# Ordering of the tensor engine's end-of-round transposes against the vector engine's run-end queries in a three-round GNN kernel

A Trainium2 kernel in raw Bass, reviewed for correctness before it was run.

## The reference

~~~python
import numpy as np
import jax
import jax.numpy as jnp
def _softmax(x, axis=-1):
    return jax.nn.softmax(x, axis=axis)
def _gelu(x):
    return jax.nn.gelu(x, approximate=True)
def _silu(x):
    return jax.nn.silu(x)
def _sigmoid(x):
    return jax.nn.sigmoid(x)
def _layernorm(x, axis=-1, eps=1e-05):
    m = jnp.mean(x, axis=axis, keepdims=True)
    v = jnp.var(x, axis=axis, keepdims=True)
    return (x - m) / jnp.sqrt(v + eps)
def _scatter_add(tgt, idx, src, axis=0):
    return tgt.at[idx].add(src)
def _segment_sum(src, seg, n):
    return jax.ops.segment_sum(src, seg, n)
kernel_name = 'mk_gnn_resnorm_d2_gnn_r16_6e7d3a'
def setup_inputs(seed: int=0):
    np.random.seed(seed)
    _w = jnp.asarray
    def _rec_inputs():
        import jax
        import jax.numpy as jnp
        _gk = jax.random.key(seed)
        x = -0.0006008 + 1.001 * jax.random.normal(jax.random.fold_in(_gk, 1), (6250, 256), jnp.float32)
        src = jax.random.randint(jax.random.fold_in(_gk, 2), (100000,), 0, 6250, jnp.int32)
        dst = jnp.minimum((6250 * jax.random.uniform(jax.random.fold_in(_gk, 3), (100000,)) ** 2.0).astype(jnp.int32), 99999)
        _o = jnp.argsort(dst, stable=True)
        src = src[_o]
        dst = dst[_o]
        edge_attr_64 = -9.77346e-05 + 0.999888 * jax.random.normal(jax.random.fold_in(_gk, 12), (100000, 64), jnp.float32)
        return (x, src, dst, edge_attr_64)
    x, src, dst, edge_attr_64 = _rec_inputs()
    def _L0_gnn_setup():
        import jax, jax.numpy as jnp
        import numpy as np
        N_NODES = 625
        N_EDGES = 20000
        D = 256
        key = jax.random.key(seed)
        k1, k2, k3, k4, k5 = jax.random.split(key, 5)
        x = jax.random.normal(k1, (N_NODES, D), dtype=jnp.float32)
        src = jax.random.randint(k2, (N_EDGES,), 0, N_NODES, dtype=jnp.int32)
        dst = jax.random.randint(k3, (N_EDGES,), 0, N_NODES, dtype=jnp.int32)
        s = 1.0 / np.sqrt(D)
        theta_w = jax.random.uniform(k4, (D, D), jnp.float32, -s, s)
        theta_b = jnp.zeros((D,), jnp.float32)
        phi_w = jax.random.uniform(k5, (D, D), jnp.float32, -s, s)
        phi_b = jnp.zeros((D,), jnp.float32)
        return {'x': x, 'src': src, 'dst': dst, 'theta_w': theta_w, 'theta_b': theta_b, 'phi_w': phi_w, 'phi_b': phi_b}
    _L0_gnn_all = _L0_gnn_setup()
    _L0_gnn_in = {k: v for k, v in _L0_gnn_all.items() if k in ('theta_w', 'theta_b', 'phi_w', 'phi_b')}
    del _L0_gnn_all
    def _L1_gnn_setup():
        import jax, jax.numpy as jnp
        import numpy as np
        N_NODES = 3125
        N_EDGES = 50000
        FEAT = 256
        EDIM = 64
        OUT = 256
        key = jax.random.key(seed)
        ks = jax.random.split(key, 12)
        s_in = 1.0 / np.sqrt(FEAT)
        s_u = 1.0 / np.sqrt(OUT + EDIM)
        s_ro = 1.0 / np.sqrt(OUT)
        return {'x': jax.random.normal(ks[0], (N_NODES, FEAT), jnp.float32), 'he': jax.random.normal(ks[1], (N_EDGES, EDIM), jnp.float32), 'src': jax.random.randint(ks[2], (N_EDGES,), 0, N_NODES, jnp.int32), 'dst': jax.random.randint(ks[3], (N_EDGES,), 0, N_NODES, jnp.int32), 'W_in': jax.random.normal(ks[4], (FEAT, OUT), jnp.float32) * s_in, 'b_in': jnp.zeros((OUT,), jnp.float32), 'W_u0': jax.random.normal(ks[5], (OUT + EDIM, OUT), jnp.float32) * s_u, 'b_u0': jnp.zeros((OUT,), jnp.float32), 'W_u1': jax.random.normal(ks[6], (OUT + EDIM, OUT), jnp.float32) * s_u, 'b_u1': jnp.zeros((OUT,), jnp.float32), 'W_ro': jax.random.normal(ks[7], (OUT, OUT), jnp.float32) * s_ro, 'b_ro': jnp.zeros((OUT,), jnp.float32)}
    _L1_gnn_all = _L1_gnn_setup()
    _L1_gnn_in = {k: v for k, v in _L1_gnn_all.items() if k in ('W_in', 'b_in', 'W_u0', 'b_u0', 'W_u1', 'b_u1', 'W_ro', 'b_ro')}
    del _L1_gnn_all
    return {'x': x, 'src': src, 'dst': dst, 'edge_attr_64': edge_attr_64, 'L0_gnn_theta_w': _L0_gnn_in['theta_w'], 'L0_gnn_theta_b': _L0_gnn_in['theta_b'], 'L0_gnn_phi_w': _L0_gnn_in['phi_w'], 'L0_gnn_phi_b': _L0_gnn_in['phi_b'], 'L1_gnn_W_in': _L1_gnn_in['W_in'], 'L1_gnn_b_in': _L1_gnn_in['b_in'], 'L1_gnn_W_u0': _L1_gnn_in['W_u0'], 'L1_gnn_b_u0': _L1_gnn_in['b_u0'], 'L1_gnn_W_u1': _L1_gnn_in['W_u1'], 'L1_gnn_b_u1': _L1_gnn_in['b_u1'], 'L1_gnn_W_ro': _L1_gnn_in['W_ro'], 'L1_gnn_b_ro': _L1_gnn_in['b_ro']}
def reference(x, src, dst, edge_attr_64, L0_gnn_theta_w, L0_gnn_theta_b, L0_gnn_phi_w, L0_gnn_phi_b, L1_gnn_W_in, L1_gnn_b_in, L1_gnn_W_u0, L1_gnn_b_u0, L1_gnn_W_u1, L1_gnn_b_u1, L1_gnn_W_ro, L1_gnn_b_ro):
    import jax
    import jax.numpy as jnp
    def _L0_gnn_ref(x, src, dst, theta_w, theta_b, phi_w, phi_b):
        import jax, jax.numpy as jnp
        import numpy as np
        N_NODES = 625
        N_EDGES = 20000
        D = 256
        x_src = x[src]
        x_dst = x[dst]
        theta_x = (x_dst - x_src) @ theta_w.T + theta_b
        phi_x = x_src @ phi_w.T + phi_b
        e = jax.nn.relu(theta_x + phi_x)
        out = jax.ops.segment_max(e, dst, num_segments=x.shape[0])
        return jnp.where(jnp.isfinite(out), out, 0.0)
    def _L1_gnn_ref(x, he, src, dst, W_in, b_in, W_u0, b_u0, W_u1, b_u1, W_ro, b_ro):
        import jax, jax.numpy as jnp
        import numpy as np
        N_NODES = 3125
        N_EDGES = 50000
        FEAT = 256
        EDIM = 64
        OUT = 256
        n = x.shape[0]
        hv = x @ W_in + b_in
        deg = jax.ops.segment_sum(jnp.ones_like(dst, jnp.float32), dst, num_segments=n)
        has_in = (deg > 0)[:, None]
        for W, b in ((W_u0, b_u0), (W_u1, b_u1)):
            m = jnp.concatenate([hv[src], he], axis=-1)
            m = jax.nn.relu(m @ W + b)
            msg = jax.ops.segment_max(m, dst, num_segments=n)
            hv = jnp.where(has_in, msg + hv, hv)
        return jax.nn.relu(hv @ W_ro + b_ro)
    x = _layernorm(x + _L0_gnn_ref(x, src, dst, L0_gnn_theta_w, L0_gnn_theta_b, L0_gnn_phi_w, L0_gnn_phi_b), axis=-1)
    x = _layernorm(x + _L1_gnn_ref(x, edge_attr_64, src, dst, L1_gnn_W_in, L1_gnn_b_in, L1_gnn_W_u0, L1_gnn_b_u0, L1_gnn_W_u1, L1_gnn_b_u1, L1_gnn_W_ro, L1_gnn_b_ro), axis=-1)
    return x
_drawn_inputs = setup_inputs
def setup_inputs(seed=0):
    import zlib
    import numpy as np
    out = dict(_drawn_inputs(seed))
    spreads = {'L0_gnn_theta_b': (0.0, 0.1),
     'L0_gnn_phi_b': (0.0, 0.1),
     'L1_gnn_b_in': (0.0, 0.1),
     'L1_gnn_b_u0': (0.0, 0.1),
     'L1_gnn_b_u1': (0.0, 0.338),
     'L1_gnn_b_ro': (0.0, 0.315)}
    factors = {}
    for name, (base, spread) in spreads.items():
        noise = np.random.default_rng([zlib.crc32(name.encode()), seed]).standard_normal(out[name].shape)
        drawn = base * np.exp(spread * noise) if base else spread * noise
        out[name] = jnp.asarray(drawn.astype(out[name].dtype))
    for name, factor in factors.items():
        out[name] = (out[name] * factor).astype(out[name].dtype)
    return out
~~~

## The kernel before

This version failed with a data race:

~~~text
PsumBankConflict: PSUM bank conflict (core 0): PE WRITE(side_ps) and the earlier DVE READ(side_ps) both use PSUM bank 4, partitions 0-31, and nothing orders them: the earlier instruction is DVE instruction #1468 and engine PE is only synchronized with DVE instructions through #1467. Two engines may not access one 2048-byte PSUM bank within the same 32-partition quadrant at the same time, reads included and whether or not their bytes overlap (here partitions 0-127 on DVE and 0-127 on PE): the bank is one single-ported RAM per partition and the hardware does not arbitrate. On trn2 the NEFF runs to completion and NRT reports TRAINIUM_NC_ERROR_TYPE_PSUM_COLLISION (NRT_EXEC_COMPLETED_WITH_ERR, code 1004), a colliding read can return corrupted data and a colliding Activation or DVE write is mostly dropped; measured for every pairing of a PE write, an Activation read or write and a DVE read or write in one block, clean across quadrants and across banks. Order the two with a semaphore wait, or put them on different banks. (neuron-cc's scheduler fences such pairs, in a pass concourse does not run; Tile serializes the accesses to each PSUM bank.)
[cut]
~~~

~~~python
import concourse.bass as bass
from concourse import mybir
from concourse.alu_op_type import AluOpType as ALU
from contextlib import ExitStack
P = 128
NODES, EDGES, D, ED = 6250, 100000, 256, 64
KH = D // P
BODY = 16
TURNS = -(-EDGES // (P * BODY))
STEPS = TURNS * BODY
SLOTS = P * STEPS
CH = 4
NCH = BODY // CH
PAIRS = BODY // 2
BANKS = 4
HALF = BODY // 2
TILES = -(-NODES // P)
GT = 7
GROUPS = TILES // GT
NPAD = TILES * P
ROUNDS = 3
EPS = 1e-5
LOWEST = -3.0e38
FAR = 1 << 20
NONE_LOW, NONE_ZERO, SPARE = SLOTS, SLOTS + 1, SLOTS + 2
QSTEPS = 12
NORM_STEPS = 3 * GT + 2
CONV, IN, NEXT0, NEXT1, OUT = range(5)
assert GROUPS * GT == TILES and TURNS == TILES
def gnn_kernel(nc, a):
    f32, bf16, i32 = mybir.dt.float32, mybir.dt.bfloat16, mybir.dt.int32
    ACT = mybir.ActivationFunctionType
    tables = [nc.dram_tensor(f"table{r}", [NPAD, D], f32, kind="Internal").ap() for r in range(ROUNDS)]
    runs = nc.dram_tensor("runs", [SPARE + P, D], f32, kind="Internal").ap()
    runs_by_part = runs[0:SLOTS, :].rearrange("(p t) f -> p t f", p=P)
    x1T = nc.dram_tensor("x1T", [P, TILES * D], f32, kind="Internal").ap()
    halves = lambda w: w.rearrange("(h k) o -> k h o", h=KH)
    ctx = ExitStack()
    with ctx:
        def sb(name, shape, dt=f32):
            return ctx.enter_context(nc.sbuf_tensor(name, shape, dt))
        def sem(name):
            return ctx.enter_context(nc.semaphore(name))
        x_sb = sb("x_sb", [P, TILES, D])
        hv_sb = sb("hv_sb", [P, TILES, D])
        gath = sb("gath", [P, BODY, D])
        hist = sb("hist", [P, BODY, D])
        he_sb = sb("he_sb", [P, NCH, CH // 2 * P])
        src_sb = sb("src_sb", [P, STEPS], i32)
        dst_i = sb("dst_i", [P, STEPS], i32)
        dst_f = sb("dst_f", [P, STEPS + 1])
        keep = sb("keep", [P, STEPS])
        lift = sb("lift", [P, STEPS])
        idx_ring = sb("idx_ring", [P, BODY], i32)
        end_low = sb("end_low", [P, TILES], i32)
        end_zero = sb("end_zero", [P, TILES], i32)
        fix_from = sb("fix_from", [P, 1], i32)
        fix_to = sb("fix_to", [P, 1], i32)
        fix_rows = sb("fix_rows", [P, D])
        fix_T = sb("fix_T", [P, KH, P])
        lastrow = sb("lastrow", [P, P])
        lastrow_i = sb("lastrow_i", [P, P], i32)
        joins = sb("joins", [P, P])
        joins_lift = sb("joins_lift", [P, P])
        w_theta = sb("w_theta", [P, KH, D])
        w_phi = sb("w_phi", [P, KH, D])
        w_diff = sb("w_diff", [P, KH, D])
        w_in = sb("w_in", [P, KH, D])
        w_inT = sb("w_inT", [P, KH, D])
        w_n0 = sb("w_n0", [P, KH, D])
        w_in_n0 = sb("w_in_n0", [P, KH, D])
        w_n1 = sb("w_n1", [P, KH, D])
        w_ro = sb("w_ro", [P, KH, D])
        w_e = [sb(f"w_e{r}", [P, 2 * D]) for r in range(2)]
        b_in_col = sb("b_in_col", [P, KH])
        b_in_cols = sb("b_in_cols", [P, KH, P])
        b_full = sb("b_full", [P, 5, D])
        b_add = sb("b_add", [P, D])
        b_parts = sb("b_parts", [P, 5, D], bf16)
        rest = sb("rest", [P, 5, D])
        part = [sb(f"part{n}", [P, 5, D], bf16) for n in range(3)]
        row_is = sb("row_is", [P, 3])
        ones_bf = sb("ones_bf", [P, P], bf16)
        none_rows = sb("none_rows", [1, 2 * D])
        ident = sb("ident", [P, P])
        col_no = sb("col_no", [P, P])
        part_no = sb("part_no", [P, 1])
        node_no = sb("node_no", [P, 1])
        bounds = sb("bounds", [P, 2])
        next_i = sb("next_i", [P, 2], i32)
        next_f = sb("next_f", [P, 2])
        onehot = sb("onehot", [P, P])
        above = sb("above", [P, P])
        junk = sb("junk", [P, STEPS])
        counts = sb("counts", [P, 3])
        found = sb("found", [P, 4])
        at_end = sb("at_end", [P, 4])
        back_T = sb("back_T", [P, D])
        stats = sb("stats", [P, GT, nc.vector.BN_STATS_DIM])
        mv = sb("mv", [P, GT, nc.vector.BN_AGGR_DIM])
        std = sb("std", [P, GT])
        rstd = sb("rstd", [P, GT])
        shift = sb("shift", [P, GT])
        eps_col = sb("eps_col", [P, 1])
        work = [gath[:, k, :] for k in range(GT)]
        xT_ring = [gath[:, GT + k, :] for k in range(GT)]
        turned = [hist[:, k, :] for k in range(GT)]
        staged = [hist[:, GT + k, :] for k in range(GT)]
        assert 2 * GT < BODY
        edge_ps = ctx.enter_context(nc.psum_tensor("edge_ps", [P, BANKS, 2 * D], f32))
        side_ps = ctx.enter_context(nc.psum_tensor("side_ps", [P, 4, 2 * D], f32))
        product_ps = [edge_ps[:, k // 2, (k % 2) * D:(k % 2 + 1) * D] for k in range(GT)]
        turned_ps = [side_ps[:, k // 2, (k % 2) * D:(k % 2 + 1) * D] for k in range(GT)]
        tile_pairs = [(k, min(k + 2, GT)) for k in range(0, GT, 2)]
        pair_end = [min(k - k % 2 + 2, GT) for k in range(GT)]
        query_ps = side_ps[:, 0:2, :].rearrange("p b f -> p (b f)")
        back_ps = side_ps[:, 2, 0:D]
        cleared = sem("cleared")
        conv_loaded = sem("conv_loaded")
        w_loaded = sem("w_loaded")
        x_loaded = sem("x_loaded")
        none_written = sem("none_written")
        consts_made = sem("consts_made")
        setup_step = sem("setup_step")
        weights_mult = sem("weights_mult")
        xT_landed = [sem(f"xT_landed{k}") for k in range(GT)]
        staged_written = sem("staged_written")
        waits_met = sem("waits_met")
        idx_ready = sem("idx_ready")
        gathered = [sem(f"gathered{c}") for c in range(NCH)]
        he_loaded = [sem(f"he_loaded{c}") for c in range(NCH)]
        pair_summed = sem("pair_summed")
        state_done = sem("state_done")
        stored = [sem(f"stored{h}") for h in range(2)]
        query = sem("query")
        dst_rows = sem("dst_rows")
        back_loaded = sem("back_loaded")
        back_product = sem("back_product")
        back_kept = sem("back_kept")
        fix_turned = sem("fix_turned")
        fix_scanned = sem("fix_scanned")
        fix_back = sem("fix_back")
        fix_read = sem("fix_read")
        fix_joined = sem("fix_joined")
        fix_written = sem("fix_written")
        row_landed = [sem(f"row_landed{k}") for k in range(GT)]
        tile_made = sem("tile_made")
        norm_step = sem("norm_step")
        std_ready = sem("std_ready")
        normed = sem("normed")
        x1_kept = sem("x1_kept")
        x1T_written = sem("x1T_written")
        tile_turned = sem("tile_turned")
        turned_out = sem("turned_out")
        product = sem("product")
        product_out = sem("product_out")
        conv_loads = [(w_theta[:, :, :], halves(a["theta_wT"])), (w_phi[:, :, :], halves(a["phi_wT"]))]
        weight_loads = [
            (src_sb[:, :], a["src"]), (dst_i[:, :], a["dst"]),
            (next_i[0:P - 1, 0:1], a["dst"][1:P, 0:1]), (next_i[0:P - 1, 1:2], a["dst"][1:P, STEPS - 1:STEPS]),
            (lastrow_i[:, :], a["dst_last"].partition_broadcast(P)),
            (w_inT[:, :, :], halves(a["W_inT"])), (w_n0[:, :, :], halves(a["W_u0"][0:D, :])),
            (b_in_col[:, :], a["b_in"].rearrange("(h k) -> k h", h=KH)),
            (rest[:, CONV, :], a["theta_b"].partition_broadcast(P)), (b_add[:, :], a["phi_b"].partition_broadcast(P)),
            (rest[:, NEXT0, :], a["b_u0"].partition_broadcast(P)),
            (b_full[:, IN, :], a["b_in"].partition_broadcast(P)),
            (b_full[:, NEXT1, :], a["b_u1"].partition_broadcast(P)),
            (b_full[:, OUT, :], a["b_ro"].partition_broadcast(P)),
            (w_in[:, :, :], halves(a["W_in"])), (w_n1[:, :, :], halves(a["W_u1"][0:D, :])),
            (w_ro[:, :, :], halves(a["W_ro"])),
        ] + [(w_e[r][ED * s:ED * (s + 1), D * s:D * (s + 1)], a[f"W_u{r}"][D:D + ED, :])
             for r in range(2) for s in range(2)]
        CLEARS = 3
        setup_at = {}
        def of_tile(t, g, k):
            return t[:, bass.ds(g * GT + k, 1), :].rearrange("p a f -> p (a f)")
        def of_group(t, g):
            return t[:, bass.ds(g * GT, GT), :]
        def wait_turnable(eng, r, g, k):
            if r == 0:
                eng.wait_ge(normed, g * GT + k + 1)
            else:
                eng.wait_ge(tile_made, (r - 1) * TILES + g * GT + k + 1)
        block = ctx.enter_context(nc.Block())
        @block.vector
        def _(dve):
            done = [0]
            V = nc.vector
            def after():
                dve.wait_ge(setup_step, done[0])
            def step(ins):
                ins.then_inc(setup_step, 1)
                done[0] += 1
            dve.sem_inc(state_done, 2 * BANKS)
            dve.sem_inc(query, 1)
            dve.sem_inc(back_kept, 1)
            V.memset(next_i[:, :], FAR).then_inc(cleared, 1)
            V.memset(w_e[0][:, :], 0.0).then_inc(cleared, 1)
            V.memset(w_e[1][:, :], 0.0).then_inc(cleared, 1)
            step(V.memset(none_rows[:, 0:D], LOWEST))
            step(V.memset(none_rows[:, D:], 0.0))
            setup_at["none rows"] = done[0]
            dve.wait_ge(conv_loaded, 16 * len(conv_loads))
            step(V.tensor_tensor(w_diff[:, :, :], w_phi[:, :, :], w_theta[:, :, :], ALU.subtract))
            setup_at["conv weights"] = done[0]
            step(V.memset(hist[:, BODY - 1, :], 0.0))
            step(V.memset(ones_bf[:, :], 1.0))
            step(V.memset(eps_col[:, :], EPS))
            dve.wait_ge(consts_made, 2)
            step(V.tensor_scalar(ident[:, :], col_no[:, :], part_no[:, 0:1], None, ALU.is_equal))
            for n in range(3):
                step(V.tensor_scalar(row_is[:, n:n + 1], part_no[:, :], float(n), None, ALU.is_equal))
            dve.wait_ge(w_loaded, 16 * len(weight_loads))
            for h in range(KH):
                step(V.tensor_copy(b_in_cols[:, h, :], b_in_col[:, h:h + 1].to_broadcast([P, P])))
            setup_at["b_in columns"] = done[0]
            step(V.tensor_copy(dst_f[:, 0:STEPS], dst_i[:, :]))
            step(V.tensor_scalar(dst_f[:, STEPS:], part_no[:, :], float(STEPS), None, ALU.mult))
            step(V.tensor_copy(next_f[:, :], next_i[:, :]))
            step(V.tensor_copy(lastrow[:, :], lastrow_i[:, :]))
            step(V.memset(keep[:, 0:1], 0.0))
            step(V.memset(joins[:, 0:1], 0.0))
            after()
            step(V.tensor_tensor(keep[:, 1:], dst_f[:, 1:STEPS], dst_f[:, 0:STEPS - 1], ALU.is_equal))
            step(V.tensor_tensor(joins[:, 1:], lastrow[:, 1:], lastrow[:, 0:P - 1], ALU.is_equal))
            step(V.tensor_copy(bounds[:, 0:1], dst_f[:, 0:1]))
            step(V.tensor_copy(bounds[:, 1:2], next_f[:, 0:1]))
            after()
            step(V.memset(bounds[0:1, 0:1], 0.0))
            step(V.tensor_scalar(lift[:, :], keep[:, :], 1.0, -LOWEST, ALU.subtract, ALU.mult))
            step(V.tensor_scalar(joins_lift[:, :], joins[:, :], 1.0, -LOWEST, ALU.subtract, ALU.mult))
            step(V.tensor_copy(node_no[:, :], part_no[:, :]))
            after()
            def pick_rows(q, along):
                dve.wait_ge(query, QSTEPS * q + 1)
                V.tensor_scalar(above[:, :], along, bounds[:, 0:1], None, ALU.is_ge).then_inc(query, 1)
                dve.wait_ge(query, QSTEPS * q + 2)
                V.scalar_tensor_tensor(onehot[:, :], along, bounds[:, 1:2], above[:, :], ALU.is_lt,
                                       ALU.mult).then_inc(query, 1)
            def find_ends(q, nodes, at_low, at_zero, by):
                dve.wait_ge(dst_rows, q + 1)
                n = [QSTEPS * q + 3]
                def then(ins):
                    ins.then_inc(query, 1)
                    n[0] += 1
                def earlier():
                    dve.wait_ge(query, n[0])
                then(V.tensor_scalar(junk[:, :], query_ps[:, 0:STEPS], nodes, 0.0, ALU.is_le, ALU.add,
                                     accum_out=counts[:, 0:1]))
                earlier()
                then(V.tensor_scalar(junk[:, :], query_ps[:, 0:STEPS], nodes, 0.0, ALU.is_lt, ALU.add,
                                     accum_out=counts[:, 1:2]))
                then(V.tensor_scalar(counts[:, 2:3], counts[:, 0:1], query_ps[:, STEPS:STEPS + 1], -1.0, ALU.add, ALU.add))
                earlier()
                then(V.tensor_tensor(found[:, 0:1], counts[:, 0:1], counts[:, 1:2], ALU.is_gt))
                for m, (none, at) in enumerate(((NONE_LOW, at_low), (NONE_ZERO, at_zero))):
                    then(V.tensor_scalar(found[:, 1 + m:2 + m], counts[:, 2:3], float(none), None, ALU.subtract))
                earlier()
                for m, (none, at) in enumerate(((NONE_LOW, at_low), (NONE_ZERO, at_zero))):
                    then(V.tensor_scalar(at, found[:, 1 + m:2 + m], found[:, 0:1], float(none), ALU.mult, ALU.add))
                then(V.tensor_scalar(bounds[:, :], bounds[:, :], by, None, ALU.subtract))
                then(V.tensor_scalar(node_no[:, :], node_no[:, :], by, None, ALU.add))
            pick_rows(0, lastrow[:, :])
            find_ends(0, dst_f[:, STEPS - 1:STEPS], at_end[:, 0:1], at_end[:, 1:2], 0.0)
            dve.wait_ge(query, QSTEPS + 1)
            step(V.tensor_copy(fix_from[:, :], at_end[:, 0:1]))
            step(V.tensor_tensor(at_end[:, 2:3], dst_f[:, STEPS - 1:STEPS], next_f[:, 1:2], ALU.not_equal))
            step(V.tensor_scalar(at_end[:, 3:4], part_no[:, :], float(SPARE), None, ALU.add))
            after()
            step(V.tensor_tensor(at_end[:, 0:1], at_end[:, 0:1], at_end[:, 3:4], ALU.subtract))
            after()
            step(V.scalar_tensor_tensor(fix_to[:, :], at_end[:, 0:1], at_end[:, 2:3], at_end[:, 3:4], ALU.mult, ALU.add))
            setup_at["rows to fix"] = done[0]
            dve.wait_ge(weights_mult, 1)
            step(V.tensor_copy(w_in_n0[:, :, :], side_ps[:, 2:4, 0:D]))
            step(V.tensor_tensor(b_full[:, NEXT0, :], side_ps[:, 2, D:], rest[:, NEXT0, :], ALU.add))
            step(V.tensor_tensor(b_full[:, CONV, :], rest[:, CONV, :], b_add[:, :], ALU.add))
            after()
            step(V.tensor_copy(part[0][:, :, :], b_full[:, :, :]))
            after()
            step(V.tensor_tensor(rest[:, :, :], b_full[:, :, :], part[0][:, :, :], ALU.subtract))
            after()
            step(V.tensor_copy(part[1][:, :, :], rest[:, :, :]))
            after()
            step(V.tensor_tensor(rest[:, :, :], rest[:, :, :], part[1][:, :, :], ALU.subtract))
            after()
            step(V.tensor_copy(part[2][:, :, :], rest[:, :, :]))
            step(V.tensor_scalar(b_parts[:, :, :], part[0][:, :, :], row_is[:, 0:1], None, ALU.mult))
            for m in (1, 2):
                after()
                step(V.scalar_tensor_tensor(b_parts[:, :, :], part[m][:, :, :], row_is[:, m:m + 1], b_parts[:, :, :],
                                            ALU.mult, ALU.add))
            setup_at["all"] = done[0]
            def edge_maxima(r, i):
                for j in range(BODY):
                    if r == 0 and j == HALF:
                        pick_rows(i + 1, col_no[:, :])
                    if j % HALF == 0:
                        dve.wait_ge(stored[j // HALF], (r * TURNS + i + 1) * 16)
                    if j % 2 == 0:
                        dve.wait_ge(pair_summed, (r * TURNS + i) * PAIRS + j // 2 + 1 + PAIRS)
                    dve.wait_ge(state_done, (r * TURNS + i) * BODY + j + 2 * BANKS)
                    fresh = lift if r == 0 else keep
                    V.scalar_tensor_tensor(hist[:, j, :], hist[:, (j - 1) % BODY, :], fresh[:, bass.ds(i * BODY + j, 1)],
                                           edge_ps[:, (j // 2) % BANKS, (j % 2) * D:(j % 2 + 1) * D],
                                           ALU.add if r == 0 else ALU.mult, ALU.max).then_inc(state_done, 1)
                if r == 0:
                    find_ends(i + 1, node_no[:, 0:1], end_low[:, bass.ds(i, 1)], end_zero[:, bass.ds(i, 1)], float(P))
                if r < 2:
                    dve.wait_ge(back_product, r * TILES + i + 2)
                    V.tensor_copy(hv_sb[:, bass.ds(i, 1), :].rearrange("p a f -> p (a f)"), back_ps).then_inc(back_kept, 1)
            def join_runs(r):
                dve.wait_ge(fix_turned, r + 1)
                for h in range(KH):
                    V.tensor_tensor_scan(fix_T[:, h, :], (joins_lift if r == 0 else joins)[:, :],
                                         side_ps[:, 0, h * P:(h + 1) * P], 0.0,
                                         ALU.add if r == 0 else ALU.mult, ALU.max).then_inc(fix_scanned, 1)
                dve.wait_ge(fix_back, r + 1)
                dve.wait_ge(fix_read, 16 * (r + 1))
                V.tensor_tensor(fix_rows[:, :], side_ps[:, 1, 0:D], fix_rows[:, :], ALU.max).then_inc(fix_joined, 1)
            def norm_factors(n, g, tiles, summed):
                base = NORM_STEPS * (n * GROUPS + g)
                for k in range(GT):
                    summed(k).then_inc(norm_step, 1)
                    dve.wait_ge(norm_step, base + 2 * k + 1)
                    V.bn_stats(stats[:, k, :], tiles[k]).then_inc(norm_step, 1)
                dve.wait_ge(norm_step, base + 2 * GT)
                dve.sem_inc(waits_met, 1)
                for k in range(GT):
                    V.bn_aggr(mv[:, k, :], stats[:, k, :]).then_inc(norm_step, 1)
                dve.wait_ge(std_ready, n * GROUPS + g + 1)
                V.reciprocal(rstd[:, :], std[:, :]).then_inc(norm_step, 1)
                dve.wait_ge(norm_step, base + 3 * GT + 1)
                V.scalar_tensor_tensor(shift[:, :], mv[:, :, 0:1].rearrange("p k o -> p (k o)"), -1.0, rstd[:, :], ALU.mult,
                                       ALU.mult).then_inc(norm_step, 1)
            def conv_sums(g):
                def summed(k):
                    dve.wait_ge(row_landed[k], 16 * (g + 1))
                    dve.wait_ge(turned_out, g * GT + k + 1)
                    if k == 0:
                        dve.wait_ge(x1_kept, 16 * (g + 1))
                    return V.scalar_tensor_tensor(work[k], of_tile(hv_sb, g, k), 0.0, of_tile(x_sb, g, k), ALU.max, ALU.add)
                norm_factors(0, g, work, summed)
            def copy_tiles(r, g):
                for k in range(GT):
                    dve.wait_ge(row_landed[k], 16 * (r * GROUPS + g + 1))
                    dve.wait_ge(turned_out, r * TILES + g * GT + k + 1)
                    V.tensor_copy(work[k], of_tile(hv_sb, g, k)).then_inc(tile_made, 1)
            def out_sums(g):
                def summed(k):
                    dve.wait_ge(product, ROUNDS * TILES + g * GT + pair_end[k] + GT)
                    if k == 0:
                        dve.wait_ge(staged_written, 16 * (ROUNDS * GROUPS + g))
                    return V.scalar_tensor_tensor(staged[k], product_ps[k], 0.0, of_tile(x_sb, g, k), ALU.max, ALU.add)
                norm_factors(1, g, staged, summed)
            for r in range(ROUNDS):
                with dve.Fori(0, TURNS) as i:
                    edge_maxima(r, i)
                join_runs(r)
                if r == 0:
                    dve.wait_ge(x_loaded, 16)
                    with dve.Fori(0, GROUPS) as g:
                        conv_sums(g)
                if r == 1:
                    with dve.Fori(0, GROUPS) as g:
                        copy_tiles(1, g)
                if r == 2:
                    copy_tiles(2, 0)
                    with dve.Fori(0, GROUPS - 1) as g:
                        copy_tiles(2, g + 1)
                        out_sums(g)
                    out_sums(GROUPS - 1)
        @block.sync
        def _(sp):
            for h in range(2):
                sp.sem_inc(stored[h], 16)
            sp.sem_inc(x1_kept, 16)
            sp.sem_inc(x1T_written, 16)
            for to, of in conv_loads:
                sp.dma_start(to, of).then_inc(conv_loaded, 16)
            sp.wait_ge(cleared, CLEARS)
            for to, of in weight_loads:
                with nc.allow_non_contiguous_dma("small layouts"):
                    sp.dma_start(to, of).then_inc(w_loaded, 16)
            def write_table(r, g):
                sp.wait_ge(product_out, (r * GROUPS + g + 1) * GT + GT)
                sp.dma_start(tables[r][bass.ds(g * GT * P, GT * P), :].rearrange("(k p) f -> p k f", p=P),
                             hist[:, GT:2 * GT, :]).then_inc(staged_written, 16)
            def store_runs(r, i):
                for h in range(2):
                    sp.wait_ge(state_done, (r * TURNS + i) * BODY + (h + 1) * HALF + 2 * BANKS)
                    sp.dma_start(runs_by_part[:, bass.ds(i * BODY + h * HALF, HALF), :],
                                 hist[:, h * HALF:(h + 1) * HALF, :]).then_inc(stored[h], 16)
            def keep_x1(g):
                sp.wait_ge(normed, (g + 1) * GT)
                sp.dma_start(of_group(x_sb, g), gath[:, 0:GT, :]).then_inc(x1_kept, 16)
                sp.wait_ge(turned_out, (g + 1) * GT + GT)
                sp.dma_start(x1T[:, bass.ds(g * GT * D, GT * D)],
                             hist[:, 0:GT, :].rearrange("p k f -> p (k f)")).then_inc(x1T_written, 16)
            with sp.Fori(0, GROUPS) as g:
                write_table(0, g)
            sp.wait_ge(setup_step, setup_at["none rows"])
            sp.dma_start(runs[NONE_LOW:NONE_ZERO + 1, :].rearrange("a f -> (a f)").unsqueeze(0),
                         none_rows[:, :]).then_inc(none_written, 16)
            sp.dma_start(x_sb[:, :, :], a["x"].rearrange("(t p) f -> p t f", p=P)).then_inc(x_loaded, 16)
            with sp.Fori(0, TURNS) as i:
                store_runs(0, i)
            with sp.Fori(0, GROUPS) as g:
                keep_x1(g)
                write_table(1, g)
            with sp.Fori(0, TURNS) as i:
                store_runs(1, i)
            with sp.Fori(0, GROUPS) as g:
                write_table(2, g)
            with sp.Fori(0, TURNS) as i:
                store_runs(2, i)
            with sp.Fori(0, GROUPS - 1) as g:
                sp.wait_ge(normed, (GROUPS + g + 1) * GT)
                sp.dma_start(a["out"][bass.ds(g * GT * P, GT * P), :].rearrange("(k p) f -> p k f", p=P),
                             hist[:, GT:2 * GT, :]).then_inc(staged_written, 16)
            first, full = (GROUPS - 1) * GT * P, GT - 1
            sp.wait_ge(normed, 2 * TILES)
            sp.dma_start(a["out"][first:first + full * P, :].rearrange("(k p) f -> p k f", p=P),
                         hist[:, GT:GT + full, :]).then_inc(staged_written, 16)
            left = NODES - first - full * P
            sp.dma_start(a["out"][NODES - left:NODES, :], staged[full][0:left, :]).then_inc(staged_written, 16)
            sp.wait_ge(staged_written, 16 * ((ROUNDS + 1) * GROUPS + 1))
        @block.gpsimd
        def _(pool):
            nc.gpsimd.iota(col_no[:, :], [[1, P]], base=0, channel_multiplier=0,
                           allow_small_or_imprecise_dtypes=True).then_inc(consts_made, 1)
            nc.gpsimd.iota(part_no[:, :], [[0, 1]], base=0, channel_multiplier=1,
                           allow_small_or_imprecise_dtypes=True).then_inc(consts_made, 1)
            with pool.Fori(0, GROUPS) as g:
                for k in range(GT):
                    pool.wait_ge(product, g * GT + k + 1)
                    pool.dma_start(xT_ring[k], a["xT"][:, bass.ds((g * GT + k) * D, D)]).then_inc(xT_landed[k], 16)
            def gather_edges(r, i):
                for c in range(NCH):
                    if c % (NCH // 2) == 0:
                        pool.wait_ge(idx_ready, (r * TURNS + i) * 2 + c // (NCH // 2) + 1)
                    pool.wait_ge(pair_summed, (r * TURNS + i) * PAIRS + (c + 1) * CH // 2)
                    pool.sem_inc(waits_met, 1)
                    for j in range(c * CH, (c + 1) * CH):
                        pool.indirect_dma_start(gath[:, j, :], None, tables[r],
                                                bass.IndirectOffsetOnAxis(idx_ring[:, j:j + 1], 0)).then_inc(gathered[c], 16)
            def join_partitions(r):
                for h in range(2):
                    pool.wait_ge(stored[h], 16 * (TURNS * (r + 1) + 1))
                if r == 0:
                    pool.wait_ge(setup_step, setup_at["rows to fix"])
                pool.indirect_dma_start(fix_rows[:, :], None, runs[0:SLOTS, :],
                                        bass.IndirectOffsetOnAxis(fix_from[:, 0:1], 0)).then_inc(fix_read, 16)
                pool.wait_ge(fix_joined, r + 1)
                pool.indirect_dma_start(runs, bass.IndirectOffsetOnAxis(fix_to[:, 0:1], 0), fix_rows[:, :],
                                        None).then_inc(fix_written, 16)
            def add_maxima(r):
                pool.wait_ge(fix_written, 16 * (r + 1))
                pool.wait_ge(back_kept, (r + 1) * TILES + 1 if r < 2 else 2 * TILES + 1)
                if r == 0:
                    pool.wait_ge(none_written, 16)
                    pool.wait_ge(query, QSTEPS * (TILES + 1) + 1)
                for t in range(TILES):
                    if t >= GT:
                        pool.wait_ge(row_landed[t % GT], 16 * (r * GROUPS + t // GT))
                    rows = (end_low if r == 0 else end_zero)[:, t:t + 1]
                    pool.indirect_dma_start(hv_sb[:, t, :], None, runs[0:SPARE, :], bass.IndirectOffsetOnAxis(rows, 0),
                                            compute_op=ALU.add).then_inc(row_landed[t % GT], 16)
            for r in range(ROUNDS):
                pool.wait_ge(staged_written, 16 * GROUPS * (r + 1))
                with pool.Fori(0, TURNS) as i:
                    gather_edges(r, i)
                join_partitions(r)
                add_maxima(r)
        @block.scalar
        def _(act):
            act.sem_inc(turned_out, GT)
            act.sem_inc(product_out, GT)
            def stage(r, g):
                for k, end in tile_pairs:
                    act.wait_ge(product, r * TILES + g * GT + end + GT)
                    if k == 0 and not (r == 0 and isinstance(g, int)):
                        act.wait_ge(staged_written, 16 * (r * GROUPS + g))
                    nc.scalar.copy(hist[:, GT + k:GT + end, :].rearrange("p k f -> p (k f)"),
                                   edge_ps[:, k // 2, 0:(end - k) * D]).then_inc(product_out, end - k)
            def feed_edges(r, i):
                for c in range(NCH):
                    act.wait_ge(pair_summed, (r * TURNS + i) * PAIRS + (c + 1) * CH // 2)
                    if r > 0:
                        act.dma_start(he_sb[:, c, :], a["he"][:, bass.ds((i * NCH + c) * (CH // 2) * P, CH // 2 * P)]
                                      ).then_inc(he_loaded[c], 16)
                    if c % 2 == 1:
                        j = (c - 1) * CH
                        nc.scalar.copy(idx_ring[:, j:j + 2 * CH], src_sb[:, bass.ds(i * BODY + j, 2 * CH)]
                                       ).then_inc(idx_ready, 1)
                if r < 2:
                    act.wait_ge(back_product, r * TILES + i + 1)
                    act.dma_start(back_T[:, :], (a["xT"] if r == 0 else x1T)[:, bass.ds(i * D, D)]).then_inc(back_loaded, 16)
            def turn_out(r, g):
                for k, end in tile_pairs:
                    act.wait_ge(tile_turned, r * TILES + g * GT + end)
                    act.wait_ge(product, r * TILES + g * GT + end + GT)
                    if r == 0 and k == 0:
                        act.wait_ge(x1T_written, 16 * (g + 1))
                    nc.scalar.copy(hist[:, k:end, :].rearrange("p k f -> p (k f)"),
                                   side_ps[:, k // 2, 0:(end - k) * D]).then_inc(turned_out, end - k)
            def layer_norm(n, g, tiles):
                act.wait_ge(norm_step, NORM_STEPS * (n * GROUPS + g) + 3 * GT)
                nc.scalar.activation(std[:, :], mv[:, :, 1:2].rearrange("p k o -> p (k o)"), ACT.Sqrt,
                                     bias=eps_col[:, 0:1]).then_inc(std_ready, 1)
                act.wait_ge(norm_step, NORM_STEPS * (n * GROUPS + g + 1))
                for k in range(GT):
                    nc.scalar.activation(tiles[k], tiles[k], ACT.Identity, bias=shift[:, k:k + 1],
                                         scale=rstd[:, k:k + 1]).then_inc(normed, 1)
            stage(0, 0)
            with act.Fori(1, GROUPS) as g:
                stage(0, g)
            act.wait_ge(w_loaded, 16 * len(weight_loads))
            with act.Fori(0, TURNS) as i:
                feed_edges(0, i)
            layer_norm(0, 0, work)
            turn_out(0, 0)
            with act.Fori(1, GROUPS) as g:
                layer_norm(0, g, work)
                stage(1, g - 1)
                turn_out(0, g)
            stage(1, GROUPS - 1)
            act.wait_ge(x1T_written, 16 * (GROUPS + 1))
            with act.Fori(0, TURNS) as i:
                feed_edges(1, i)
            with act.Fori(0, GROUPS) as g:
                turn_out(1, g)
                stage(2, g)
            with act.Fori(0, TURNS) as i:
                feed_edges(2, i)
            turn_out(2, 0)
            with act.Fori(0, GROUPS - 1) as g:
                turn_out(2, g + 1)
                layer_norm(1, g, staged)
            layer_norm(1, GROUPS - 1, staged)
        @block.tensor
        def _(pe):
            T = nc.tensor
            pe.sem_inc(pair_summed, PAIRS)
            pe.sem_inc(product, GT)
            pe.sem_inc(back_product, 1)
            def linear(to, left, right, bias=None):
                for h in range(KH):
                    last = T.matmul(to, left[:, h * P:(h + 1) * P], right[:, h, :], start=(h == 0),
                                    stop=(bias is None and h == KH - 1))
                if bias is not None:
                    last = T.matmul(to, ones_bf[:, :], b_parts[:, bias, :], start=False, stop=True)
                return last
            pe.wait_ge(setup_step, setup_at["conv weights"])
            with pe.Fori(0, GROUPS) as g:
                for k in range(GT):
                    pe.wait_ge(xT_landed[k], 16 * g + 16)
                    pe.wait_ge(product_out, g * GT + pair_end[k])
                    linear(product_ps[k], xT_ring[k], w_diff).then_inc(product, 1)
            def pick(q):
                pe.wait_ge(query, QSTEPS * q + 3)
                for lo, hi in ((0, 2 * D), (2 * D, STEPS + 1)):
                    last = T.matmul(query_ps[:, lo:hi], onehot[:, :], dst_f[:, lo:hi], start=True, stop=True)
                last.then_inc(dst_rows, 1)
            pick(0)
            pe.wait_ge(setup_step, setup_at["b_in columns"])
            for m in range(KH):
                for h in range(KH):
                    T.matmul(side_ps[:, 2 + m, 0:D], w_inT[:, h, m * P:(m + 1) * P], w_n0[:, h, :], start=(h == 0),
                             stop=(h == KH - 1))
            for h in range(KH):
                last = T.matmul(side_ps[:, 2, D:], b_in_cols[:, h, :], w_n0[:, h, :], start=(h == 0), stop=(h == KH - 1))
            last.then_inc(weights_mult, 1)
            def messages(r, i):
                for c in range(NCH):
                    if r > 0:
                        pe.wait_ge(he_loaded[c], 16 * ((r - 1) * TURNS + i + 1))
                    for q in range(c * CH // 2, (c + 1) * CH // 2):
                        pe.wait_ge(state_done, ((r * TURNS + i) * PAIRS + q + 1) * 2)
                        bank = edge_ps[:, q % BANKS, :]
                        if r > 0:
                            at = (q % (CH // 2)) * P
                            T.matmul(bank, he_sb[:, c, at:at + P], w_e[r - 1][:, :], start=True, stop=False)
                        if q == c * CH // 2:
                            pe.wait_ge(gathered[c], 16 * CH * (r * TURNS + i + 1))
                        T.matmul(bank, ident[:, :], gath[:, 2 * q:2 * q + 2, :].rearrange("p s f -> p (s f)"),
                                 start=(r == 0), stop=True).then_inc(pair_summed, 1)
                    if c == 1 and r < 2:
                        pe.wait_ge(back_loaded, 16 * (r * TILES + i + 1))
                        pe.wait_ge(back_kept, r * TILES + i + 1)
                        linear(back_ps, back_T, w_theta if r == 0 else w_in,
                               CONV if r == 0 else IN).then_inc(back_product, 1)
                if r == 0:
                    pick(i + 1)
            def turn(r, g):
                for k in range(GT):
                    wait_turnable(pe, r, g, k)
                    pe.wait_ge(turned_out, r * TILES + g * GT + pair_end[k])
                    for h in range(KH):
                        last = T.transpose(turned_ps[k][:, h * P:(h + 1) * P], work[k][:, h * P:(h + 1) * P], ident[:, :])
                    last.then_inc(tile_turned, 1)
            def multiply(r, g):
                for k in range(GT):
                    pe.wait_ge(turned_out, r * TILES + g * GT + k + 1 + GT)
                    if r < 2:
                        pe.wait_ge(product_out, (r + 1) * TILES + g * GT + pair_end[k])
                    elif not (isinstance(g, int) and g == 0):
                        pe.wait_ge(norm_step, NORM_STEPS * (GROUPS + g - 1) + 2 * pair_end[k] - 1)
                    linear(product_ps[k], turned[k], (w_in_n0, w_n1, w_ro)[r],
                           (NEXT0, NEXT1, OUT)[r]).then_inc(product, 1)
            for r in range(ROUNDS):
                if r == 0:
                    pe.wait_ge(setup_step, setup_at["all"])
                    pe.wait_ge(product_out, TILES + GT)
                with pe.Fori(0, TURNS) as i:
                    messages(r, i)
                pe.wait_ge(state_done, (r + 1) * STEPS + 2 * BANKS)
                for h in range(KH):
                    last = T.transpose(side_ps[:, 0, h * P:(h + 1) * P], hist[:, BODY - 1, h * P:(h + 1) * P], ident[:, :])
                last.then_inc(fix_turned, 1)
                pe.wait_ge(fix_scanned, KH * (r + 1))
                for h in range(KH):
                    last = T.transpose(side_ps[:, 1, h * P:(h + 1) * P], fix_T[:, h, :], ident[:, :])
                last.then_inc(fix_back, 1)
                pe.wait_ge(fix_joined, r + 1)
                if r < 2:
                    with pe.Fori(0, GROUPS) as g:
                        turn(r, g)
                        multiply(r, g)
                else:
                    turn(2, 0)
                    multiply(2, 0)
                    with pe.Fori(1, GROUPS) as g:
                        turn(2, g)
                        multiply(2, g)
def kernel(x, src, dst, edge_attr_64, L0_gnn_theta_w, L0_gnn_theta_b, L0_gnn_phi_w, L0_gnn_phi_b, L1_gnn_W_in,
           L1_gnn_b_in, L1_gnn_W_u0, L1_gnn_b_u0, L1_gnn_W_u1, L1_gnn_b_u1, L1_gnn_W_ro, L1_gnn_b_ro):
    import numpy as np
    import concourse.bacc as bacc
    from concourse.bass_utils import run_bass_kernel_spmd
    def pad(v, n, fill=0):
        v = np.asarray(v)
        return np.concatenate([v, np.full((n - v.shape[0],) + v.shape[1:], fill, v.dtype)])
    x_pad = pad(x, NPAD)
    dst_pad = pad(dst, SLOTS, NPAD).reshape(P, STEPS)
    he = pad(edge_attr_64, SLOTS).reshape(P, STEPS // 2, 2, ED)
    arrays = {
        "x": x_pad,
        "xT": x_pad.reshape(TILES, P, KH, P).transpose(3, 0, 2, 1).reshape(P, TILES * D),
        "src": pad(src, SLOTS).reshape(P, STEPS),
        "dst": dst_pad,
        "dst_last": dst_pad[:, STEPS - 1],
        "he": he.transpose(2, 3, 1, 0).reshape(P, STEPS // 2 * P),
        "theta_wT": np.asarray(L0_gnn_theta_w).T, "theta_b": L0_gnn_theta_b,
        "phi_wT": np.asarray(L0_gnn_phi_w).T, "phi_b": L0_gnn_phi_b,
        "W_in": L1_gnn_W_in, "W_inT": np.asarray(L1_gnn_W_in).T, "b_in": L1_gnn_b_in,
        "W_u0": L1_gnn_W_u0, "b_u0": L1_gnn_b_u0, "W_u1": L1_gnn_W_u1, "b_u1": L1_gnn_b_u1,
        "W_ro": L1_gnn_W_ro, "b_ro": L1_gnn_b_ro,
    }
    nc = bacc.Bacc("TRN2", target_bir_lowering=False, num_devices=1)
    given, aps = {}, {}
    for name, v in arrays.items():
        v = np.ascontiguousarray(v)
        given[f"in_{name}"] = v
        aps[name] = nc.dram_tensor(f"in_{name}", v.shape, mybir.dt.from_np(v.dtype), kind="ExternalInput").ap()
    aps["out"] = nc.dram_tensor("out_nodes", [NODES, D], mybir.dt.float32, kind="ExternalOutput").ap()
    gnn_kernel(nc, aps)
    return run_bass_kernel_spmd(nc, [given], core_ids=[0]).results[0]["out_nodes"]
~~~

## The change

The kernel runs three rounds of gather, running segment maximum and node update, with every engine ordered by hand-written semaphores. In round 0 the vector engine also reads query results from PSUM to find where each node's run of edges ends. The same PSUM area then takes the transposes that join runs across partitions. The change makes the tensor engine wait until all 50 queries are finished before it writes that area at the end of round 0.

~~~diff
--- before.py
+++ after.py
@@ -614,8 +614,10 @@
                     pe.wait_ge(product_out, TILES + GT)
                 with pe.Fori(0, TURNS) as i:
                     messages(r, i)
                 pe.wait_ge(state_done, (r + 1) * STEPS + 2 * BANKS)
+                if r == 0:
+                    pe.wait_ge(query, QSTEPS * (TILES + 1) + 1)
                 for h in range(KH):
                     last = T.transpose(side_ps[:, 0, h * P:(h + 1) * P], hist[:, BODY - 1, h * P:(h + 1) * P], ident[:, :])
                 last.then_inc(fix_turned, 1)
                 pe.wait_ge(fix_scanned, KH * (r + 1))
~~~

## The check

The check is the build for the chip, then a run in the instruction-level simulator with its race detector on. The run must end, and the outputs must be finite and agree with the reference within bounds. The ways it can end:

A. it passes
B. a data race: two accesses to the same memory (SBUF, PSUM or DRAM) that nothing orders, a PSUM bank conflict among them
C. a semaphore race: a wait that different increments can meet, or an increment or clear that is not ordered with a wait and can change what the wait sees
D. deadlock or hang: instructions wait on each other for ever, whether the build finds the cycle, the simulator stops, or the run times out
E. NaN or inf turns up in an output or on the way
F. wrong values: finite, but they differ from the reference by more than the check allows
G. a read of memory that was never written or still holds another tile's data, or an access out of bounds
H. the build refuses the kernel: no space, an operand or instruction that the hardware rules do not allow, or a check of the builder such as low-precision accumulation
I. the chip stops the program with an error

## The review, before the run

**The reported conflict.** `query_ps` spans banks 4 and 5, and the closing transpose writes `side_ps[:, 0, ...]`, bank 4. DVE issues 57 compute instructions in setup and 29 per round-0 trip. In the last trip the sixteenth maximum is #1467 and the first read in `find_ends` is #1468, exactly the reported pair.

The new wait is `QSTEPS * (TILES + 1) + 1` = 601. `query` starts at 1, and 50 queries add 12 each, so 601 is the completion of the last step. Only DVE increments it. The last `pick` comes earlier in PE order, so the wait cannot deadlock. Bank 5 is covered too. Rounds 1 and 2 have no queries.

**Join, safe.**
- `fix_turned`, `fix_scanned`, `fix_back` and `fix_joined` alternate PE and DVE on banks 4 and 5.
- `fix_joined` follows the last `back_ps` read in DVE order, so bank 6 is free for `turn`.

**Group loops, safe.**
- `turned_out` and `product_out` start at 7, and `pair_end` covers both tiles of a bank.
- The `product` wait in `turn_out` is 42 too low to protect `turned`. However, `tile_turned` comes after the previous `multiply` in PE order.
- `norm_step` advances 23 per group. The wait `2 * pair_end[k] - 1` matches the second sum of each bank.
- `staged_written` ends at 16·29, which equals the final wait.
- The interleaving in rounds 0 and 2 shows no cycle.

**`x1_kept`, doubtful.** `keep_x1(g)` copies `gath[:, 0:GT, :]` into `x_sb` by DMA. The only wait is `dve.wait_ge(x1_kept, 16 * (g + 1))` inside `conv_sums`. The semaphore starts at 16, so at g = 6 the wait of 112 covers copies 0 to 5. Copy 6 brings it to 128, and no engine waits for 128.

Two later accesses need that completion. Round 1 gathers write `gath[:, j, :]` over the copy's source. `out_sums(GROUPS - 1)` reads the `x_sb` tiles it writes.

Pool waits on `staged_written` and `idx_ready`, and ACT waits on `x1T_written`. `staged_written` and `x1T_written` belong to later DMAs from the same SP queue. The Trainium skill's page "DMA: Bandwidth & Descriptors" says one queue does not order two DMAs and that a dependent access should wait on the first DMA's own semaphore. Its strongly ordered semaphore write may make this benign in silicon when both transfers use all 16 engines. A happens-before detector that credits only waited semaphores would still report it.

**Bank 0 at the start of rounds 1 and 2, doubtful.** In `messages(1, 0)` the first matmul is the `he_sb` product into bank 0. It precedes the `gathered[0]` wait.
- Its `state_done` wait is 786, reached during round 0.
- Its other wait is `he_loaded[0]`, from a DMA that ACT issues after `stage(1, GROUPS - 1)`, whose copies read bank 0.
- PE's last `product_out` wait is 98, which covers only `stage(1, 5)`.
- ACT waits on `x1T_written` and `pair_summed` before that DMA, and neither implies the final stage copies.

The skill's "PSUM — Partial Sum Buffer" page says a sequencer instruction waits only for earlier engine instructions to be dispatched, not completed. The DMA is therefore weak evidence that the copies finished. Round 2 has the same shape with `stage(2, 6)`. Round 0 has an explicit `product_out` wait at this point; rounds 1 and 2 do not.

**Other memory, safe.**
- `hist` reuse is chained through `stored`, `staged_written`, `x1T_written` and `pair_summed`.
- `hv_sb` accumulation waits for `back_kept` and the previous `row_landed`.
- `runs` is rewritten only after DVE has seen every `row_landed`.
- Spare rows are never read, and scatter targets are unique.

**Numerics, safe.** `LOWEST` stays finite in every addition, and relu removes it. Padded nodes have zero variance, but epsilon keeps the reciprocal finite. Slot numbers stay below 2^24. The bias split into three bf16 parts keeps fp32 accuracy.

The hand-off from the round-0 node update into round 1 deserves the least trust, above all the unwaited final `x1_kept`. The run had never passed the first join, so none of this has been checked yet.

A 0.24, B 0.63, C 0.03, D 0.02, E 0.01, F 0.04, G 0.01, H 0.01, I 0.01

Forecast: B.

## The result

The version failed with a data race.

~~~text
PsumBankConflict: PSUM bank conflict (core 0): PE WRITE(edge_ps) and the earlier Activation READ(edge_ps) both use PSUM bank 0, partitions 0-31, and nothing orders them: the earlier instruction is Activation instruction #284 and engine PE is only synchronized with Activation instructions through #283. Two engines may not access one 2048-byte PSUM bank within the same 32-partition quadrant at the same time, reads included and whether or not their bytes overlap (here partitions 0-127 on Activation and 0-127 on PE): the bank is one single-ported RAM per partition and the hardware does not arbitrate. On trn2 the NEFF runs to completion and NRT reports TRAINIUM_NC_ERROR_TYPE_PSUM_COLLISION (NRT_EXEC_COMPLETED_WITH_ERR, code 1004), a colliding read can return corrupted data and a colliding Activation or DVE write is mostly dropped; measured for every pairing of a PE write, an Activation read or write and a DVE read or write in one block, clean across quadrants and across banks. Order the two with a semaphore wait, or put them on different banks. (neuron-cc's scheduler fences such pairs, in a pass concourse does not run; Tile serializes the accesses to each PSUM bank.)
Prior Instruction I-2700 : ACT TensorCopy out=[dt.float32@hist_set+1792:[[4096, 128], [1, 512]]] in=[dt.float32@edge_ps_set:[[2048, 128], [1, 512]]]  update:S[product_out]+=2
Current Instruction I-3282 :  PE Matmult wait:S[state_done]>=R[PE_tmp_3279] out=[dt.float32@edge_ps_set:[[2048, 128], [1, 512]]] in=[dt.float32@w_e0_set:[[512, 128], [1, 512]], dt.float32@he_sb_set:[[1024, 128], [1, 128]]] start_tensor_calc=True stop_tensor_calc=False tile_size=(128, 128) tile_position=(0, 0) 
~~~

## The repair

A later version passed the same check. Against the failing version:

~~~diff
--- before.py
+++ after.py
@@ -611,7 +611,7 @@
             for r in range(ROUNDS):
                 if r == 0:
                     pe.wait_ge(setup_step, setup_at["all"])
-                    pe.wait_ge(product_out, TILES + GT)
+                pe.wait_ge(product_out, (r + 1) * TILES + GT)
                 with pe.Fori(0, TURNS) as i:
                     messages(r, i)
                 pe.wait_ge(state_done, (r + 1) * STEPS + 2 * BANKS)
~~~

## Why

The fault is a missing wait at the round boundary. `edge_ps` holds the update products (`product_ps`) at the end of one round and the edge messages at the start of the next. ACT empties the products in `stage`. In the failing version, PE's wait before `messages` for the last of those copies exists only for round 0:

`if r == 0:` … `pe.wait_ge(product_out, TILES + GT)`

The tool's number can be counted out, from one, with DMA issues included in the ACT count:
- `stage(0, g)`: 7 groups of 4 copies, 28.
- `feed_edges(0, i)`: 49 trips of two index copies and one `back_T` DMA, 147, which reaches 175.
- `layer_norm(0, 0, work)` and `turn_out(0, 0)`: 8 and 4, which reaches 187.
- The six trips of layer norm, `stage(1, g - 1)` and `turn_out(0, g)`: 16 each, which reaches 283.

#284 is therefore the first copy of `stage(1, GROUPS - 1)`. Its output offset, `hist_set+1792` = 7·256, and its `product_out+=2` fit.

PE's knowledge of ACT stops at #283. In `multiply(0, 6)` the last `turned_out` wait is 42 + 6 + 1 + 7 = 56. That is the increment of the last `turn_out` copy, #283. PE's last `product_out` wait is 49 + 42 + 7 = 98. The semaphore starts at 7, gains 49 from round 0 and 42 from `stage(1, 0)` to `stage(1, 5)`. `stage(1, 6)` brings it to 105, and PE waits for nothing above 98 before the messages of round 1; its next `product_out` waits, 100 to 105, are in `multiply(1, 0)`.

The current instruction multiplies `he_sb` at offset 0 by `w_e0` into bank 0, so r = 1, c = 0, q = 0. Its `state_done` wait is met by round-0 maxima. The preceding `he_loaded[0]` wait concerns a DMA that ACT issues after the copies. The tool gave no credit for that issue order.

Only this first matmul is exposed. `write_table(1, 6)` waits for `product_out` 105, Pool waits for `staged_written` 224, and its gathers raise `gathered[0]`. PE waits for `gathered[0]` only after the `he_sb` matmul, so everything later in the round is covered. For the same reason the failing trip is the first of round 1.

The repair moves the wait out of the `if` and makes it `pe.wait_ge(product_out, (r + 1) * TILES + GT)`. That is 56, 105 and 154 for the three rounds. Round 0 is unchanged. At 105, all four copies of `stage(1, 6)` have completed, because each increment is attached to its copy. This is a real order and not a way to quiet the check. It adds no cycle: the copies need products that PE has already finished and `staged_written` 208, from `write_table(1, 5)`.

The value 154 closes the same gap for `stage(2, 6)` in round 2. No run shows that gap failing by itself, since the run stopped in round 1. Moving the `gathered` wait ahead of the `he_sb` matmul should also work by the chain above (not run).

The earlier change, the `query` wait of 601, has nothing to do with this fault. The old conflict no longer appears, and the run got past the first join and exposed the next one. The `x1_kept` waits are untouched in the version that passed. Why the detector accepts them is not settled here.

## On a chip

It can do harm: the tool message and the Trainium skill's page "PSUM — Partial Sum Buffer" say that a PE write meeting an ACT read in one bank and quadrant raises a collision error and can corrupt the read. The affected copy feeds rows of `tables[1]`. No timing of this overlap is shown, and the `he` load stands between the two instructions, so how often a chip would hit it is open.

## The review in hindsight

The forecast was right, and the section "Bank 0 at the start of rounds 1 and 2" named the exact pair. The deciding step was "PE's last `product_out` wait is 98, which covers only `stage(1, 5)`". It went with the refusal to take the `he_sb` DMA as proof that earlier ACT copies had finished. The review also saw that the matmul precedes the `gathered[0]` wait and that round 0 has the wait the other rounds lack.

The real flaw is the ranking. It gave the least trust to "above all the unwaited final `x1_kept`". The repaired version passed with those lines unchanged, so the check does not object to them. The review's own remark, that strongly ordered semaphore writes may make that case benign when both transfers use 16 engines, pointed the other way. The bank 0 gap had no such escape: no semaphore PE had waited on carried the last `stage` copies.

## What to carry to other kernels

When one PSUM area changes role between phases, check each phase boundary for a wait that reaches the final count of the last reader, and be suspicious of such a wait under `if r == 0`. Look first at the first instruction of the new phase, which may run ahead of the wait that covers all the others. A DMA issued after an engine's compute instruction does not show that the compute instruction has completed, unless the issuing engine had waited for it or drained before issuing the DMA; otherwise wait, for example, on the semaphore attached to it. After a race is cured, recount the later hand-offs, because the run stopped before reaching them.
